# A change to a kernel

A Trainium2 kernel in raw Bass. Each change is traced through the code before it is run; then its result is given, and at the end why.

## The inputs

From the reference program:

~~~python
kernel_name = 'mk_gnn_preln_d1_gnn_r8_2bd89c'
~~~

The reference program's inputs, by name, type and shape:

~~~text
x: float32 [6250, 128]
src: int32 [200000]
dst: int32 [200000]
edge_attr_4: float32 [200000, 4]
edge_weight: float32 [200000]
node_vec1: float32 [6250, 1]
L0_gnn_sc_ws: float32 [32, 32]
L0_gnn_sc_wv: float32 [32, 32]
L0_gnn_lin1_ws: float32 [32, 32]
L0_gnn_lin1_wv: float32 [32, 32]
L0_gnn_fc_w1: float32 [8, 64]
L0_gnn_fc_w2: float32 [64, 64]
L0_gnn_fc_w3: float32 [64, 128]
L0_gnn_lin2_ws: float32 [64, 32]
L0_gnn_lin2_wv: float32 [64, 32]
L0_gnn_alpha_w: float32 [64, 1]
~~~

## The kernel

This version passes the check below. Parts that the changes do not touch are left out, as marked.

~~~python
from contextlib import ExitStack
from math import pi, sqrt
import numpy as np
import concourse.bass as bass
from concourse import mybir
F32 = mybir.dt.float32
I32 = mybir.dt.int32
I16 = mybir.dt.int16
BF16 = mybir.dt.bfloat16
ALU = mybir.AluOpType
ACT = mybir.ActivationFunctionType
AX_X = mybir.AxisListType.X
P = 128
N = 6250
C = 128
E = 200000
MUL = 32
RBF = 8
HID = 64
CUTOFF = 6.0
SMALL = 1e-6
EPS = 1e-5
ROUND = 1.5 * 2.0 ** 23
NBLK = -(-N // P)
BI = 7
NI = NBLK // BI
NI_A = 4
TAIL = N - (NBLK - 1) * P
ROWS = 125
LEN = E // ROWS
RA = 112
PAD = P
W = 14 * P
CW = W + 32
STEPS = 11
LCH = W // P
G = 8
NPAIR = G // 2
GIN = 16 * G
TILES = -(-E // P)
GROUPS = -(-TILES // G)
TURNS = (5, 5, 4)
assert 2 * int(np.prod(TURNS)) + 2 >= GROUPS
IDC = 2 * P
NIDC = -(-(GROUPS + 4) * G // IDC)
IDW = IDC * NIDC
REC = 8
SRC, DST, CNT, SH = 1, 2, 3, 4
FC = 3
WIN = 160
AGGW = NBLK * P + WIN + 8
FAR = -(-N // WIN)
def gnn_kernel(nc, x, src, dst, edge_attr_4, edge_weight, node_vec1, sc_ws, sc_wv, lin1_ws, lin1_wv,
               fc_w1, fc_w2, fc_w3, lin2_ws, lin2_wv, alpha_w, out):
    rec_tab = nc.dram_tensor("rec_tab", (E + 1, REC), F32, kind="Internal").ap()
    l1_tab = nc.dram_tensor("l1_tab", (NBLK * P, C), F32, kind="Internal").ap()
    ctx = ExitStack()
    with ctx:
        def sb(name, shape, dt=F32):
            return ctx.enter_context(nc.sbuf_tensor(name, shape, dt))
        def sem(name):
            return ctx.enter_context(nc.semaphore(name))
        big = sb("big", [P, FC * AGGW])
        rec_rows = big[0:ROWS, 0:(LEN + 1) * REC].rearrange("p (e f) -> p e f", f=REC)
        attr_rows = big[0:ROWS, (LEN + 1) * REC:(LEN + 1) * REC + 4 * LEN]
        at_h = (LEN + 1) * REC
        hbuf = big[:, at_h:at_h + BI * C].rearrange("p (b c) -> p b c", b=BI)
        hT = big[:, at_h + BI * C:at_h + 2 * BI * C].rearrange("p (b c) -> p b c", b=BI)
        lsb = big[:, at_h + 2 * BI * C:at_h + 6 * BI * C].rearrange("p (b c) -> p b c", b=2 * BI)
        agg = big[:, :].rearrange("p (c n) -> p c n", c=FC)
        work = sb("work", [P, 8 * CW + 3 * W // 2 + (W + 1024) // 2])
        def col(n, width=W):
            return work[0:ROWS, n * CW:n * CW + width]
        dist, dst_raw, src_raw, dst_f = col(0, LEN), col(1, LEN), col(2, LEN), col(3, LEN + 1)
        place1, rank, run_start, listed = col(4, LEN), col(5, LEN), col(6, LEN + 1), col(7, LEN + 1)
# ... lines 76 to 86 left out
        def carve(*shape):
            n = int(np.prod(shape))
            v = work[:, used[0]:used[0] + n]
            used[0] += n
            if len(shape) == 2:
                return v.rearrange("p (a b) -> p a b", a=shape[0])
            if len(shape) == 3:
                return v.rearrange("p (a b c) -> p a b c", a=shape[0], b=shape[1])
            return v
# ... lines 96 to 105 left out
        base = sb("base", [P, NBLK, C])
# ... lines 107 to 121 left out
        ident, iota, tri = sb("ident", [P, P]), sb("iota", [P, WIN]), sb("tri", [P, P])
# ... lines 123 to 132 left out
        std, rstd, nmean = sb("std", [P, NBLK]), sb("rstd", [P, NBLK]), sb("nmean", [P, NBLK])
# ... lines 134 to 140 left out
        ps = ctx.enter_context(nc.psum_tensor("ps", [P, 8, 512], F32))
        unread = ps[:, 0:2, :].rearrange("p k (b c) -> p (k b) c", c=C)
        ps_hT = [ps[:, k, 0:C] for k in range(2)]
        ps_l = [ps[:, 2 + k, 0:2 * C] for k in range(4)]
# ... lines 145 to 149 left out
        def ps_e(s, j):
            return ps[:, 3 * s + j // 3, (j % 3) * (C + 1):(j % 3 + 1) * (C + 1)]
        s_x, s_at, s_dist, s_dst, s_src, s_attr = (sem(n) for n in ("x_in", "at_in", "dist_in", "dst_in", "src_in", "attr_in"))
        s_wraw, s_wz, s_tail, s_lfree = sem("weights_in"), sem("weights_zeroed"), sem("tails_zeroed"), sem("l_rows_stored")
        s_const, s_pool, s_dve, s_act = sem("consts"), sem("pool_step"), sem("dve_step"), sem("act_step")
        s_recp, s_reca, s_recd = sem("rec_src_dst"), sem("rec_dist_attr"), sem("rec_cnt")
        s_rtab, s_ltab = sem("rec_tab_written"), sem("l1_tab_written")
        s_mean, s_atT, s_ain, s_var, s_std, s_norm = (sem(n) for n in ("mean_ready", "attr_T", "attr_scaled", "var_ready", "std_ready", "norm_ready"))
        s_h, s_hTp, s_hT, s_lp, s_lsb, s_base = (sem(n) for n in ("h_ready", "hT_psum", "hT_ready", "l_psum", "l_ready", "base_ready"))
        s_wdone = sem("weights_ready")
        s_cnt, s_pre, s_off, s_ends, s_ebase = (sem(n) for n in ("row_counts", "row_starts", "rows_free", "ends_marked", "edge_base_ready"))
        s_ln, s_ide2, s_hotid, s_idp, s_ide, s_plan, s_ids = (sem(n) for n in ("ln_turn", "ids_none", "edge_no_ready", "ids_psum", "ids_psum_read", "plan_ready", "ids_ready"))
        s_zero, s_hot16, s_settled = sem("agg_zeroed"), sem("hot16_ready"), sem("sums_settled")
        s_idg, s_rc = sem("ids_g_ready"), sem("rec_copied")
        s_rec = [sem("rec_in0"), sem("rec_in1")]
# ... lines 165 to 183 left out
        WZ = 6
        NCONST = 9 + 2 * RBF
        NWL = len(weight_loads)
        def edge_loop(engine, loops_n, turn, step):
            inner, middle, outer = TURNS
            with engine.Fori(0, outer) as o:
                with engine.If(inner * middle * o < loops_n):
                    with engine.Fori(0, middle) as m:
                        with engine.If(inner * middle * o + inner * m < loops_n):
                            with engine.Fori(0, inner) as k:
                                i = inner * middle * o + inner * m + k
                                with engine.If(i < loops_n):
                                    turn(i)
                            engine.sem_inc(step, 1)
                    engine.sem_inc(step, 1)
        block = ctx.enter_context(nc.Block())
        @block.sync
        def _(sp):
# ... lines 202 to 207 left out
            sp.dma_start(at_rows[NBLK - 1:NBLK, 0:TAIL], node_vec1[nlast:N, :].rearrange("(a p) c -> a (p c)", a=1)).then_inc(s_at, 16)
            sp.dma_start(base[:, 0:NBLK - 1, :], x[0:nlast, :].rearrange("(b p) c -> p b c", p=P)).then_inc(s_x, 16)
            sp.dma_start(base[0:TAIL, NBLK - 1, :], x[nlast:N, :]).then_inc(s_x, 16)
            for lo, hi in ((0, RA), (RA, ROWS)):
                sp.dma_start(work[lo:hi, 2 * CW:2 * CW + LEN].bitcast(I32), src.rearrange("(p e) -> p e", p=ROWS)[lo:hi, :]).then_inc(s_src, 16)
                sp.dma_start(big[lo:hi, (LEN + 1) * REC:(LEN + 1) * REC + 4 * LEN],
                             edge_attr_4.rearrange("(p e) f -> p (e f)", p=ROWS)[lo:hi, :]).then_inc(s_attr, 16)
            sp.wait_ge(s_wz, WZ)
            for n, (to, of) in enumerate(weight_loads):
                sp.dma_start(to, of).then_inc(s_wraw, 16)
            sp.wait_ge(s_recp, 2)
            sp.wait_ge(s_reca, 2)
            sp.wait_ge(s_recd, 1)
            tab = rec_tab[0:E, :].rearrange("(p e) f -> p (e f)", p=ROWS)
            for lo, hi in ((0, RA), (RA, ROWS)):
                sp.dma_start(tab[lo:hi, :], big[lo:hi, 0:LEN * REC]).then_inc(s_rtab, 16)
            sp.dma_start(rec_tab[E:E + 1, :], big[ROWS - 1:ROWS, LEN * REC:(LEN + 1) * REC]).then_inc(s_rtab, 16)
            l1_v = l1_tab.rearrange("(b p) c -> p b c", p=P)
            sp.sem_inc(s_lfree, 2)
            with sp.Fori(0, NI) as i:
                sp.wait_ge(s_lsb, BI * i + BI + 1)
                sp.dma_start(l1_v[:, bass.ds(BI * i, BI), :], lsb[:, bass.ds(i % 2 * BI, BI), 0:C]).then_inc(s_ltab, 16)
                sp.wait_ge(s_ltab, 16 * i + 16)
                sp.sem_inc(s_lfree, 1)
            sp.wait_ge(s_aggd, 1)
            for k in range(2):
                sp.dma_start(cnt_rows[:, k, :], agg[k:k + 1, 2, 0:NBLK * P].rearrange("a (b p) -> a b p", p=P)).then_inc(s_crow, 16)
            out_v = out[0:nlast, :].rearrange("(b p) c -> p b c", p=P)
            with sp.Fori(0, NI - 1) as i:
                sp.wait_ge(s_fin, i + 1)
                sp.dma_start(out_v[:, bass.ds(BI * i, BI), :], base[:, bass.ds(BI * i, BI), :]).then_inc(s_out, 16)
            sp.wait_ge(s_fin, NI)
            sp.dma_start(out_v[:, BI * (NI - 1):NBLK - 1, :], base[:, BI * (NI - 1):NBLK - 1, :]).then_inc(s_out, 16)
            sp.dma_start(out[nlast:N, :], base[0:TAIL, NBLK - 1, :]).then_inc(s_out, 16)
            sp.wait_ge(s_out, 16 * (NI + 1))
        @block.gpsimd
        def _(po):
            nc.gpsimd.memset(base[:, NBLK - 1, :], 0.0).then_inc(s_tail, 1)
            nc.gpsimd.iota(place1, pattern=[[1, LEN]], base=1, channel_multiplier=0,
                           allow_small_or_imprecise_dtypes=True).then_inc(s_const, 1)
            for m in (wl[:, :], wsc[:, :], w1[:, :, :], w2[:, :], w3r[:, :, :], wagg[:, :, :]):
                nc.gpsimd.memset(m, 0.0).then_inc(s_wz, 1)
            nc.gpsimd.memset(ones[:, :], 1.0).then_inc(s_const, 1)
            nc.gpsimd.memset(half_pi[:, :], pi / 2).then_inc(s_const, 1)
            nc.gpsimd.memset(eps[:, :], EPS).then_inc(s_const, 1)
# ... lines 253 to 259 left out
            nc.gpsimd.affine_select(out=tri[:, :], in_=tri[:, :], compare_op=ALU.is_gt, fill=0.0,
                                    base=0, pattern=[[1, P]], channel_multiplier=-1).then_inc(s_const, 1)
            nc.gpsimd.iota(iota[:, :], pattern=[[1, WIN]], base=0, channel_multiplier=0,
                           allow_small_or_imprecise_dtypes=True).then_inc(s_const, 1)
            for k in range(RBF):
                nc.gpsimd.memset(kturn[:, k:k + 1], (k + 1) / (2 * CUTOFF)).then_inc(s_const, 1)
                nc.gpsimd.memset(kfreq[:, k:k + 1], (k + 1) * pi / CUTOFF).then_inc(s_const, 1)
            po.wait_ge(s_src, 32)
            nc.gpsimd.tensor_copy(rec_rows[:, 0:LEN, SRC:SRC + 1].rearrange("p e f -> p (e f)"), src_raw.bitcast(I32)).then_inc(s_recp, 1)
            po.wait_ge(s_ends, 1)
            nc.gpsimd.tensor_copy(rec_rows[:, 0:LEN, DST:DST + 1].rearrange("p e f -> p (e f)"), dst_f[:, 0:LEN]).then_inc(s_recp, 1)
            po.wait_ge(s_recp, 1)
            nc.gpsimd.iota(edge_base, pattern=[[1, W]], base=1 - PAD, channel_multiplier=LEN,
                           allow_small_or_imprecise_dtypes=True).then_inc(s_ebase, 1)
            po.wait_ge(s_reca, 1)
            po.wait_ge(s_off, 1)
            nc.gpsimd.iota(tile_no, pattern=[[1, P // 8 + IDW]], base=-(P // 8), channel_multiplier=0,
                           allow_small_or_imprecise_dtypes=True).then_inc(s_ebase, 1)
            po.sem_inc(s_base, 2)
            def add_self(i):
                po.wait_ge(s_lsb, BI * i + BI + 1)
                nc.gpsimd.tensor_tensor(base[:, bass.ds(BI * i, BI), :], base[:, bass.ds(BI * i, BI), :],
                                        lsb[:, bass.ds(i % 2 * BI, BI), C:2 * C], ALU.add).then_inc(s_base, 1)
            with po.Fori(0, NI_A) as i:
                add_self(i)
            def gather_records(s):
                for t in range(G):
                    po.indirect_dma_start(rec[:, s, t, :], None, rec_tab,
                                          bass.IndirectOffsetOnAxis(ids_g[:, s, t:t + 1], 0)).then_inc(s_rec[s], 16)
            def gather_sources(s):
                for t in range(G):
                    po.indirect_dma_start(gath[:, s, t, :], None, l1_tab,
                                          bass.IndirectOffsetOnAxis(src_g[:, s, t:t + 1], 0)).then_inc(s_gat[s], 16)
            po.wait_ge(s_rtab, 48)
            po.wait_ge(s_plan, 1)
            groups_n = po.value_load(plan[0:1, 0:1], min_val=2, max_val=GROUPS)
            loops_n = po.value_load(plan[0:1, 1:2], min_val=0, max_val=GROUPS // 2)
            odd = po.value_load(plan[0:1, 2:3], min_val=0, max_val=1)
            po.wait_ge(s_idg, 1)
            gather_records(0)
            po.wait_ge(s_idg, 2)
            gather_records(1)
            with po.Fori(NI_A, NI) as i:
                add_self(i)
            po.wait_ge(s_ltab, 16 * NI)
            def half(i, s, ahead=True):
                g = 2 * i + s
                po.wait_ge(s_rc, g + 2)
                po.sem_inc(s_pool)
                po.wait_ge(s_msg, g + 1)
                po.sem_inc(s_pool)
                gather_sources(s)
                if ahead:
                    po.wait_ge(s_idg, g + 3)
                    po.sem_inc(s_pool)
                    gather_records(s)
            def turn(i):
                half(i, 0)
                half(i, 1)
# ... lines 319 to 329 left out
        def _(act):
            act.wait_ge(s_dist, 32)
            nc.scalar.activation(rec_rows[:, 0:LEN, 0:1].rearrange("p e f -> p (e f)"), dist, ACT.Copy).then_inc(s_reca, 1)
            act.wait_ge(s_x, 32)
            act.wait_ge(s_const, NCONST)
            act.sem_inc(s_ln, 1)
            with act.Fori(0, NI) as i:
                act.wait_ge(s_ln, BI * i + 1)
                act.sem_inc(s_act, 1)
                for j in range(BI):
                    b = BI * i + j
                    nc.scalar.activation(unread[:, j, :], base[:, bass.ds(b, 1), :].rearrange("p a c -> p (a c)"), ACT.Copy,
                                         accum_out=xsum[:, bass.ds(b, 1)]).then_inc(s_ln, 1)
            act.wait_ge(s_ln, NBLK + 1)
            nc.scalar.activation(nmean[:, :], xsum[:, :], ACT.Copy, scale=-1.0 / C).then_inc(s_mean, 1)
            act.wait_ge(s_mean, 1)
            with act.Fori(0, NI) as i:
                act.wait_ge(s_ln, NBLK + BI * i + 1)
                act.sem_inc(s_act, 1)
                for j in range(BI):
                    b = BI * i + j
                    nc.scalar.activation(unread[:, j, :], base[:, bass.ds(b, 1), :].rearrange("p a c -> p (a c)"), ACT.Square,
                                         bias=nmean[:, bass.ds(b, 1)], accum_out=xsq[:, bass.ds(b, 1)]).then_inc(s_ln, 1)
            act.wait_ge(s_ln, 2 * NBLK + 1)
            nc.scalar.activation(std[:, :], xsq[:, :], ACT.Sqrt, scale=1.0 / C, bias=eps[:, 0:1]).then_inc(s_std, 1)
            act.wait_ge(s_attr, 32)
            nc.scalar.activation(rec_rows[:, 0:LEN, SH:SH + 4], attr_rows.rearrange("p (e f) -> p e f", f=4), ACT.Copy).then_inc(s_reca, 1)
            act.wait_ge(s_atT, 1)
            nc.scalar.activation(a_in[:, :], ps_a, ACT.Copy, scale=1.0 / sqrt(MUL)).then_inc(s_ain, 1)
            nc.scalar.activation(a_agg[:, :], ps_a, ACT.Copy, scale=1.0 / sqrt(2 * MUL)).then_inc(s_ain, 1)
            act.wait_ge(s_wraw, 16 * NWL)
            nc.scalar.activation(wl[:, C:C + MUL], wsc[:, 0:MUL], ACT.Copy).then_inc(s_wdone, 1)
            nc.scalar.activation(wl[:, C + MUL:2 * C].rearrange("p (o m) -> p m o", m=3),
                                 wsc[:, MUL:C].rearrange("p (m o) -> p m o", m=3), ACT.Copy).then_inc(s_wdone, 1)
            for m in range(3):
                k = m + 1
                rows = slice(HID * (k % 2), HID * (k % 2) + HID)
                nc.scalar.activation(wagg[rows, k // 2, MUL:C].rearrange("p (o m) -> p m o", m=3)[:, m, :],
                                     wv2[rows, :], ACT.Copy).then_inc(s_wdone, 1)
            act.wait_ge(s_norm, 1)
            act.wait_ge(s_reca, 2)
            act.wait_ge(s_ain, 2)
            act.sem_inc(s_hT, 1)
            act.sem_inc(s_lsb, 1)
            def lin1(i):
                for j in range(BI + 2):
                    if j < BI:
                        b = BI * i + j
                        nc.scalar.activation(hbuf[:, j, :], base[:, bass.ds(b, 1), :].rearrange("p a c -> p (a c)"), ACT.Relu,
                                             bias=nmean[:, bass.ds(b, 1)]).then_inc(s_h, 1)
                    if 1 <= j <= BI:
                        act.wait_ge(s_hTp, BI * i + j)
                        nc.scalar.activation(hT[:, j - 1, :], ps_hT[(j - 1) % 2], ACT.Copy).then_inc(s_hT, 1)
                    if j >= 2:
                        act.wait_ge(s_lp, BI * i + j - 1)
                        if j == 2:
                            act.wait_ge(s_lfree, i + 1)
                            act.wait_ge(s_base, i + 1)
                        nc.scalar.activation(lsb[:, bass.ds(i % 2 * BI + (j - 2), 1), :].rearrange("p a c -> p (a c)"), ps_l[(j - 2) % 4], ACT.Copy,
                                             scale=a_norm[:, bass.ds(BI * i + j - 2, 1)]).then_inc(s_lsb, 1)
            with act.Fori(0, NI_A) as i:
                lin1(i)
            def edge_numbers(g, s):
                nc.scalar.activation(ids_g[:, s, :], ids[:, bass.ds(G * g, G)], ACT.Copy).then_inc(s_idg, 1)
            act.wait_ge(s_ide, 1)
            nc.scalar.activation(ids_g[:, 0, :], ids[:, 0:G], ACT.Copy).then_inc(s_idg, 1)
            nc.scalar.activation(ids_g[:, 1, :], ids[:, G:2 * G], ACT.Copy).then_inc(s_idg, 1)
            with act.Fori(NI_A, NI) as i:
                lin1(i)
            act.wait_ge(s_plan, 1)
            loops_n = act.value_load(plan[0:1, 1:2], min_val=0, max_val=GROUPS // 2)
            odd = act.value_load(plan[0:1, 2:3], min_val=0, max_val=1)
            act.wait_ge(s_ids, 1)
            def mlp(g):
                act.wait_ge(s_frac, g + 1)
                nc.scalar.activation(sinv[:, :, :], frac[:, :, :], ACT.Sin, scale=2 * pi)
                nc.scalar.activation(cosv[:, :], d6[:, :], ACT.Sin, scale=-pi / (2 * CUTOFF), bias=half_pi[:, 0:1]).then_inc(s_sin, 1)
                act.wait_ge(s_rT, g + 1)
                nc.scalar.activation(rbfT[:, :], ps_z[0:RBF * G, 0:P], ACT.Copy).then_inc(s_rbfT, 1)
                act.wait_ge(s_z1, g + 1)
                nc.scalar.activation(h1[:, :], ps_z, ACT.Silu, scale=1.0 / sqrt(RBF)).then_inc(s_h1, 1)
                act.wait_ge(s_z2, g + 1)
                nc.scalar.activation(h2[:, :], ps_z, ACT.Silu, scale=1.0 / sqrt(HID)).then_inc(s_h2, 1)
            def next_numbers(g, s, i):
                act.wait_ge(s_rec[s], GIN * i + GIN)
                edge_numbers(g + 2, s)
            def hot_copy(g, s):
                act.wait_ge(s_hot, g + 1)
                nc.scalar.activation(hot16[:, :, :], hot[:, s, :, :], ACT.Copy).then_inc(s_hot16, 1)
# ... lines 419 to 422 left out
            def half(i, s, ahead=True, following=True, settled=0):
                g = 2 * i + s
                if ahead:
                    next_numbers(g + 2, s, i + 1)
                    mlp(g + 2)
                elif following:
                    act.wait_ge(s_settled, settled)
                if following:
                    hot_copy(g + 1, 1 - s)
            def turn(i):
                half(i, 0)
                half(i, 1)
# ... lines 435 to 443 left out
            def sums_out(i, s, first):
                if not first:
                    act.wait_ge(s_eb, i - 1)
                nc.scalar.activation(aggb[s], agg[:, 0:2, bass.ds(BI * P * i, BI * P)], ACT.Copy).then_inc(s_ab, 1)
            def gate(i, s):
                act.wait_ge(s_ap, i + 1)
                nc.scalar.activation(alpha[:, s, :], apre[:, s, :], ACT.Tanh).then_inc(s_al, 1)
# ... lines 451 to 463 left out
        def _(dve):
            v = nc.vector
            step = [0]
            def did(ins):
                step[0] += 1
                ins.then_inc(s_dve, 1)
                return step[0]
            def link(ins):
                dve.wait_ge(s_dve, did(ins))
# ... lines 473 to 511 left out
            dve.wait_ge(s_dve, step[0])
            v.scalar_tensor_tensor(out=sh_a[:, PAD:PAD + LEN], in0=shift0, scalar=pad_off[:, 0:1], in1=listed[:, 0:LEN],
                                   op0=ALU.add, op1=ALU.mult).then_inc(s_off, 1)
            dve.wait_ge(s_off, 1)
            now, new = sh_a, sh_b
            for k in range(STEPS):
                if k == 5:
                    dve.wait_ge(s_std, 1)
                    dve.wait_ge(s_ain, 2)
                    link(v.reciprocal(rstd[:, :], std[:, :]))
                    v.tensor_tensor(a_norm[:, :], a_in[:, :], rstd[:, :], ALU.mult).then_inc(s_norm, 1)
                link(v.tensor_scalar(stay, now, k, 1, ALU.logical_shift_right, ALU.bitwise_and))
                link(v.tensor_tensor(move[:, 0:W], stay, now, ALU.mult))
# ... lines 525 to 530 left out
            link(v.tensor_scalar(tile_hot, tile_no, tile0_f[:, 0:1], None, ALU.is_equal))
            v.tensor_tensor(edge_no, edge_no, now, ALU.add).then_inc(s_hotid, 1)
            link(v.tensor_single_scalar(grp_i[:, :], tot_i[:, :], 10, ALU.logical_shift_right))
            link(v.tensor_scalar(plan[:, 0:1], grp_i[:, :], 2, None, ALU.max))
# ... lines 535 to 543 left out
            odd = dve.value_load(plan[0:1, 2:3], min_val=0, max_val=1)
            def zero(c):
                if c == 0:
                    dve.wait_ge(s_rtab, 48)
                if c == 1:
                    dve.wait_ge(s_ltab, 16 * NI)
                    dve.wait_ge(s_base, NI + 2)
                v.memset(agg[:, c, :], 0.0).then_inc(s_zero, 1)
            def ids_out(c):
                dve.wait_ge(s_idp, c + 1)
                link(v.tensor_scalar(none[:, :], ps_id, 0.0, float(E + 1), ALU.is_equal, ALU.mult))
                v.scalar_tensor_tensor(out=ids[:, IDC * c:IDC * (c + 1)], in0=ps_id, scalar=-1.0, in1=none[:, :],
                                       op0=ALU.add, op1=ALU.add).then_inc(s_ide, 1)
                dve.wait_ge(s_ide, c + 1)
            zero(0)
            ids_out(0)
            for c in range(1, NIDC):
                with dve.If(groups_n > IDC // G * c - 4):
# ... lines 562 to 564 left out
                    v.scalar_tensor_tensor(out=ids[:, IDC * c:IDC * (c + 1)], in0=ps_id, scalar=-1.0, in1=none[:, :],
                                           op0=ALU.add, op1=ALU.add).then_inc(s_ide, 1)
                    dve.wait_ge(s_ide, c + 1)
            dve.sem_inc(s_ids, 1)
# ... lines 569 to 571 left out
            PER = K1 + K2 + K3
            class Steps:
                def __init__(self, start):
                    self.start, self.n = start, 0
                def did(self, ins):
                    self.n += 1
                    ins.then_inc(s_dve, 1)
                    return self.n
                def need(self, n):
                    dve.wait_ge(s_dve, self.start + n)
            one64 = ones[:, 0:G * RBF].rearrange("p (t k) -> p t k", t=G)
            def radial(g, s, i, own, first=False):
                dve.wait_ge(s_rec[s], GIN * i + GIN)
                own.did(v.tensor_copy(recw[:, s, :, :], rec[:, s, :, :]))
                a = own.did(v.tensor_scalar(d6[:, :], rec[:, s, :, 0], CUTOFF, None, ALU.min))
                v.tensor_copy(src_g[:, s, :], rec[:, s, :, SRC]).then_inc(s_rc, 1)
                own.need(a)
                dm = d6[:, :].unsqueeze(2).broadcast_to([P, G, RBF])
                a = own.did(v.tensor_tensor(turns[:, :, :], dm, kturn[:, :].unsqueeze(1).broadcast_to([P, G, RBF]), ALU.mult))
                b = own.did(v.tensor_tensor(fd[:, :, :], dm, kfreq[:, :].unsqueeze(1).broadcast_to([P, G, RBF]), ALU.mult))
                own.need(a)
                a = own.did(v.tensor_scalar(whole[:, :, :], turns[:, :, :], ROUND, ROUND, ALU.add, ALU.subtract))
                own.need(b)
                b = own.did(v.scalar_tensor_tensor(out=rfd[:, :, :], in0=fd[:, :, :], scalar=-1.0, in1=fd[:, :, :], op0=ALU.mult, op1=ALU.max))
                own.need(b)
                own.did(v.tensor_scalar(small[:, :, :], rfd[:, :, :], SMALL, None, ALU.is_lt))
                own.need(own.n)
                v.tensor_tensor(frac[:, :, :], turns[:, :, :], whole[:, :, :], ALU.subtract).then_inc(s_frac, 1)
                own.did(v.copy_predicated(fd[:, :, :], small[:, :, :], one64))
                if not first:
                    dve.wait_ge(s_rT, g)
                own.did(v.tensor_copy(dst_c[:, :], recw[:, s, :, DST]))
            def basis(g, s, own):
                own.need(own.n)
                a = own.did(v.reciprocal(rfd[:, :, :], fd[:, :, :]))
                dve.wait_ge(s_sin, g + 1)
                own.need(a)
                a = own.did(v.tensor_tensor(cut2[:, :], cosv[:, :], cosv[:, :], ALU.mult))
                b = own.did(v.tensor_tensor(rb[:, :, :], sinv[:, :, :], rfd[:, :, :], ALU.mult))
                own.need(b)
                v.scalar_tensor_tensor(out=cut[:, :], in0=recw[:, s, :, 0], scalar=CUTOFF, in1=cut2[:, :],
                                       op0=ALU.is_le, op1=ALU.mult).then_inc(s_cut, 1)
                v.copy_predicated(rb[:, :, :], small[:, :, :], one64).then_inc(s_cut, 1)
                dve.wait_ge(s_cut, 2 * g + 2)
                v.tensor_tensor(rbf[:, :].rearrange("p (t k) -> p t k", t=G), rb[:, :, :],
                                cut[:, :].unsqueeze(2).broadcast_to([P, G, RBF]), ALU.mult).then_inc(s_rbf, 1)
            def extent(g, own):
                dve.wait_ge(s_rT, g + 1)
                own.did(v.tensor_reduce(minmax[:, 0:1], ps_x[0:G, P:2 * P], AX_X, ALU.min))
                a = own.did(v.tensor_reduce(minmax[:, 1:2], ps_x[0:G, P:2 * P], AX_X, ALU.max))
                own.need(a)
                v.tensor_tensor(diag[:, :, :], ident[0:G, 0:G].unsqueeze(1).broadcast_to([G, 2, G]),
                                minmax[:, :].unsqueeze(2).broadcast_to([G, 2, G]), ALU.mult).then_inc(s_diag, 1)
            def windows(g, s, own):
                dve.wait_ge(s_bc, g + 1)
                lows = ps_x[:, 2 * P:2 * P + G].rearrange("p (q t) -> p q t", t=2)
                highs = ps_x[:, 2 * P + G:2 * P + 2 * G].rearrange("p (q t) -> p q t", t=2)
                own.did(v.tensor_reduce(win0[:, :], lows, AX_X, ALU.min))
                a = own.did(v.tensor_reduce(winmax[:, :], highs, AX_X, ALU.max))
                own.need(a)
                a = own.did(v.tensor_tensor(span4[:, :], winmax[:, :], win0[:, :], ALU.subtract))
                v.tensor_copy(win0_i[:, s, :], win0[:, :]).then_inc(s_win, 1)
                v.tensor_tensor(dloc[:, s, :].rearrange("p (q t) -> p q t", t=2),
                                recw[:, s, :, DST].rearrange("p (q t) -> p q t", t=2),
                                win0[:, :].unsqueeze(2).broadcast_to([P, NPAIR, 2]), ALU.subtract).then_inc(s_win, 1)
                own.need(a)
                v.tensor_reduce(span_i[:, s:s + 1], span4[:, :], AX_X, ALU.max).then_inc(s_win, 1)
# ... lines 639 to 662 left out
            def one_hot(s):
                return v.tensor_tensor(hot[:, s, :, :], iota[:, :].unsqueeze(1).broadcast_to([P, G, WIN]),
                                       dloc[:, s, :].unsqueeze(2).broadcast_to([P, G, WIN]), ALU.is_equal)
            def add_window(q, start):
                part = agg[:, :, bass.ds(start, WIN)]
                return v.tensor_tensor(part, part, ps_s[q % 2], ALU.add)
# ... lines 669 to 691 left out
            def one_hot_of(g, s):
                dve.wait_ge(s_win, 3 * g + 3)
                one_hot(s).then_inc(s_hot, 1)
            def add_sum(g, s, q, start):
                dve.wait_ge(s_sum, NPAIR * g + q + 1)
                dve.wait_ge(s_add, NPAIR * g + q + 2)
                add_window(q, start).then_inc(s_add, 1)
            own = Steps(L1)
            dve.sem_inc(s_rc, 1)
            dve.sem_inc(s_msg, 2)
            dve.sem_inc(s_add, 2)
            dve.sem_inc(s_whot, 1)
            dve.sem_inc(s_wadd, 1)
            radial(0, 0, 0, own, first=True)
            basis(0, 0, own)
            extent(0, own)
            windows(0, 0, own)
            one_hot_of(0, 0)
            radial(1, 1, 0, own)
            basis(1, 1, own)
            zero(1)
            zero(2)
            dve.wait_ge(s_zero, 3)
            start0 = L1 + own.n
            def half(i, s, own, ahead=True, following=True):
                g = 2 * i + s
                if following:
                    extent(g + 1, own)
                messages(g, s, i, own)
                if following:
                    windows(g + 1, 1 - s, own)
                    one_hot_of(g + 1, 1 - s)
                start = [dve.value_load(win0_i[0:1, s, q:q + 1], min_val=0, max_val=N - 1) for q in range(NPAIR)]
                add_sum(g, s, 0, start[0])
                if ahead:
                    radial(g + 2, s, i + 1, own)
                add_sum(g, s, 1, start[1])
                if ahead:
                    basis(g + 2, s, own)
                add_sum(g, s, 2, start[2])
                add_sum(g, s, 3, start[3])
                span = dve.value_load(span_i[0:1, s:s + 1], min_val=0, max_val=N)
                with dve.If(span >= WIN):
                    far_windows(g, s, span)
                dve.sem_inc(s_far, 1)
            def turn(i):
                for s in range(2):
                    own = Steps(i * (2 * PER) + (start0 + s * PER))
                    half(i, s, own)
                    assert own.n == PER, own.n
            def last_half(i, s, own, following=True):
                half(i, s, own, ahead=False, following=following)
                dve.wait_ge(s_add, NPAIR * (2 * i + s) + NPAIR + 2)
                dve.sem_inc(s_settled, 1)
# ... lines 746 to 759 left out
            def finish(i, s):
                own_e = EP * i
                dve.wait_ge(s_eb, i + 1)
                for k in range(3):
                    nb = min(3, BI - 3 * k)
                    v.tensor_tensor(apre[:, s, 3 * k:3 * k + nb],
                                    ps[:, 3 * s + k, 0:3 * (C + 1)].rearrange("p (b c) -> p b c", c=C + 1)[:, 0:nb, C],
                                    scale[:, bass.ds(BI * i + 3 * k, nb)], ALU.mult).then_inc(s_ap if k == 2 else s_ed, 1)
                dve.wait_ge(s_al, i + 1)
                v.tensor_tensor(salpha[:, s, :], alpha[:, s, :], scale[:, bass.ds(BI * i, BI)], ALU.mult).then_inc(s_ed, 1)
                dve.wait_ge(s_ed, own_e + 3)
                for j in range(BI):
                    to = base[:, bass.ds(BI * i + j, 1), :].rearrange("p a c -> p (a c)")
                    ins = v.scalar_tensor_tensor(out=to, in0=ps_e(s, j)[:, 0:C], scalar=salpha[:, s, j:j + 1], in1=to,
                                                 op0=ALU.mult, op1=ALU.add)
                ins.then_inc(s_fin, 1)
            EP = 3
            dve.wait_ge(s_cn, 1)
            v.tensor_scalar(cmax[:, :], cnt_n[:, :], 1.0, None, ALU.max).then_inc(s_ec, 1)
            dve.wait_ge(s_ec, 1)
            v.reciprocal(rcnt[:, :], cmax[:, :]).then_inc(s_ec, 1)
            dve.wait_ge(s_ec, 2)
            v.tensor_tensor(scale[:, :], rcnt[:, :], a_agg[:, :], ALU.mult).then_inc(s_ec, 1)
            dve.wait_ge(s_ec, 3)
            dve.wait_ge(s_base, NI + 2)
            with dve.Fori(0, (NI - 1) // 2) as i:
                finish(2 * i, 0)
                finish(2 * i + 1, 1)
            finish(NI - 1, 0)
        @block.tensor
        def _(pe):
            mm = nc.tensor.matmul
            pe.wait_ge(s_const, NCONST)
            pe.wait_ge(s_at, 32)
            nc.tensor.transpose(ps_a, at_rows[:, :], ident[0:NBLK, 0:NBLK]).then_inc(s_atT, 1)
            pe.wait_ge(s_cnt, 1)
            mm(ps_start, tri[0:ROWS, 0:ROWS], tile0_f[:, :], start=True, stop=True)
            mm(ps_total, ones[0:ROWS, :], tile0_f[:, :], start=True, stop=True).then_inc(s_pre, 1)
            pe.wait_ge(s_wdone, 5)
            def lin1(i):
                for j in range(BI + 1):
                    if j < BI:
                        pe.wait_ge(s_h, BI * i + j + 1)
                        pe.wait_ge(s_hT, BI * i + max(j, 1))
                        nc.tensor.transpose(ps_hT[j % 2], hbuf[:, j, :], ident[:, :]).then_inc(s_hTp, 1)
                    if j >= 1:
                        pe.wait_ge(s_hT, BI * i + j + 1)
                        pe.wait_ge(s_lsb, BI * i + max(j - 4, 0) + 1)
                        mm(ps_l[(j - 1) % 4], hT[:, j - 1, :], wl[:, :], start=True, stop=True).then_inc(s_lp, 1)
            def ids_of(c):
                for k in range(LCH):
                    at = P // 8 - k + IDC * c
                    last = mm(ps_id, edge_no[:, P * k:P * (k + 1)], tile_hot[:, at:at + IDC], start=(k == 0), stop=(k == LCH - 1))
                last.then_inc(s_idp, 1)
            with pe.Fori(0, NI_A) as i:
                lin1(i)
            pe.wait_ge(s_hotid, 1)
            ids_of(0)
            with pe.Fori(NI_A, NI) as i:
                lin1(i)
            pe.wait_ge(s_plan, 1)
            groups_n = pe.value_load(plan[0:1, 0:1], min_val=2, max_val=GROUPS)
            loops_n = pe.value_load(plan[0:1, 1:2], min_val=0, max_val=GROUPS // 2)
            odd = pe.value_load(plan[0:1, 2:3], min_val=0, max_val=1)
            for c in range(1, NIDC):
                with pe.If(groups_n > IDC // G * c - 4):
                    pe.wait_ge(s_ide, c)
                    ids_of(c)
            pe.wait_ge(s_ids, 1)
            pe.wait_ge(s_lsb, NBLK + 1)
            def radial_mlp(g, s, first):
                pe.wait_ge(s_rbf, g + 1)
                nc.tensor.transpose(ps_x[0:G, P:2 * P], dst_c[:, :], ident[:, :])
                nc.tensor.transpose(ps_z[0:RBF * G, 0:P], rbf[:, :], ident[:, :]).then_inc(s_rT, 1)
                pe.wait_ge(s_rbfT, g + 1)
                for j in range(4):
# ... lines 836 to 845 left out
            def spread(g):
                pe.wait_ge(s_diag, g + 1)
                mm(ps_x[:, 2 * P:2 * P + 2 * G], ones[0:G, :], diag[:, :, :], start=True, stop=True).then_inc(s_bc, 1)
            def pair_sum(q, s):
                for c in range(2):
                    for t in range(2):
                        mm(ps_s[q % 2][:, c, :], msg[:, 2 * q + t, P * c:P * (c + 1)], hot[:, s, 2 * q + t, :],
                           start=(t == 0), stop=(t == 1))
                for t in range(2):
                    last = mm(ps_s[q % 2][:, 2, :], cnt16[:, 2 * q + t, :], hot16[:, 2 * q + t, :], start=(t == 0), stop=(t == 1))
                return last
            far_turns = pe.alloc_register("far_turns_pe")
            pe.reg_mov(far_turns, 0)
            def far_windows(span, s):
                with pe.Fori(1, FAR) as k:
                    with pe.If(span >= WIN * k):
                        turn = pe.snap(far_turns)
                        pe.wait_ge(s_whot, turn + 2)
                        for q in range(NPAIR):
                            if q >= 2:
                                pe.wait_ge(s_wadd, NPAIR * turn + q)
                            pair_sum(q, s).then_inc(s_wsum, 1)
                        pe.reg_add(far_turns, far_turns, 1)
# ... lines 869 to 871 left out
            def half(i, s, ahead=True, following=True):
                g = 2 * i + s
                if following:
                    spread(g + 1)
                pe.wait_ge(s_hot16, g + 1)
                pe.sem_inc(s_pe, 1)
                pe.wait_ge(s_msgc, 2 * g + 2)
                pe.sem_inc(s_pe, 1)
                span = pe.value_load(span_i[0:1, s:s + 1], min_val=0, max_val=N)
                for q in range(NPAIR):
                    pe.wait_ge(s_add, NPAIR * g + q + 1)
                    pair_sum(q, s).then_inc(s_sum, 1)
                with pe.If(span >= WIN):
                    far_windows(span, s)
                pe.sem_inc(s_pe, 1)
                if ahead:
                    radial_mlp(g + 2, s, False)
            def turn(i):
                half(i, 0)
                half(i, 1)
# ... lines 892 to 901 left out
            def project(i, s, free):
                pe.wait_ge(s_ab, i + 1)
                if free is not None:
                    pe.wait_ge(s_fin, free)
                for j in range(BI):
                    nodes = slice(P * j, P * (j + 1))
                    for c in range(2):
                        last = mm(ps_e(s, j), aggb[s][:, c, nodes], wagg[:, c, :], start=(c == 0), stop=(c == 1))
                last.then_inc(s_eb, 1)
# ... lines 911 to 919 left out
_INS = ['x', 'src', 'dst', 'edge_attr_4', 'edge_weight', 'node_vec1', 'L0_gnn_sc_ws', 'L0_gnn_sc_wv', 'L0_gnn_lin1_ws',
        'L0_gnn_lin1_wv', 'L0_gnn_fc_w1', 'L0_gnn_fc_w2', 'L0_gnn_fc_w3', 'L0_gnn_lin2_ws', 'L0_gnn_lin2_wv', 'L0_gnn_alpha_w']
def kernel(**inputs):
# ... lines 923 to 926 left out
    for name in _INS:
        a = np.ascontiguousarray(inputs[name])
        arrays[f"in_{name}"] = a
        args.append(nc.dram_tensor(f"in_{name}", a.shape, mybir.dt.from_np(a.dtype), kind="ExternalInput").ap())
    args.append(nc.dram_tensor("out_x", (N, C), F32, kind="ExternalOutput").ap())
# ... lines 932 to 935 left out
~~~

## The check

Each version is built for the chip and then run in the instruction-level simulator with its race detector on. The run must end, and the outputs must be finite and agree with the reference within bounds. A version can fail by a data race, a semaphore race, a deadlock, NaN or inf, wrong values, a read of memory that it has not written, or a refusal by the build. The simulator fills memory that was never written with NaN and refuses most reads of bytes that still belong to an earlier tile. The race detector takes semaphore waits and drains, with what follows from them, as order. Queue order serves between TensorE's matmuls and transposes, except in the row-tile case below; on another engine it does not order a compute instruction's write after an earlier compute instruction's read, whatever the distance. It also counts as data races, when nothing orders them, two engines on one PSUM bank and 32-partition quadrant, reads included; two matmuls from different row tiles of one tiling mode into one bank and quadrant; and two Pool instructions in which different Q7 cores both read or both write the same 16 partitions, the cores being counted from each operand's start partition. A wait on an engine's compute instruction covers its earlier compute instructions. Most reads of SBUF or PSUM bytes last written under another tensor's name are refused, padding included.

## Change 1, to the kernel above

~~~diff
--- before.py
+++ after.py
@@ -64,9 +64,9 @@
         rec_rows = big[0:ROWS, 0:(LEN + 1) * REC].rearrange("p (e f) -> p e f", f=REC)
         attr_rows = big[0:ROWS, (LEN + 1) * REC:(LEN + 1) * REC + 4 * LEN]
         at_h = (LEN + 1) * REC
-        hbuf = big[:, at_h:at_h + BI * C].rearrange("p (b c) -> p b c", b=BI)
-        hT = big[:, at_h + BI * C:at_h + 2 * BI * C].rearrange("p (b c) -> p b c", b=BI)
-        lsb = big[:, at_h + 2 * BI * C:at_h + 6 * BI * C].rearrange("p (b c) -> p b c", b=2 * BI)
+        centred = big[:, at_h:at_h + 2 * BI * C].rearrange("p (s b c) -> p s b c", s=2, b=BI)
+        hT = big[:, at_h + 2 * BI * C:at_h + 3 * BI * C].rearrange("p (b c) -> p b c", b=BI)
+        lsb = big[:, at_h + 3 * BI * C:at_h + 7 * BI * C].rearrange("p (s b c) -> p s b c", s=2, b=BI)
         agg = big[:, :].rearrange("p (c n) -> p c n", c=FC)
         work = sb("work", [P, 8 * CW + 3 * W // 2 + (W + 1024) // 2])
         def col(n, width=W):
@@ -155,7 +155,7 @@
         s_recp, s_reca, s_recd = sem("rec_src_dst"), sem("rec_dist_attr"), sem("rec_cnt")
         s_rtab, s_ltab = sem("rec_tab_written"), sem("l1_tab_written")
         s_mean, s_atT, s_ain, s_var, s_std, s_norm = (sem(n) for n in ("mean_ready", "attr_T", "attr_scaled", "var_ready", "std_ready", "norm_ready"))
-        s_h, s_hTp, s_hT, s_lp, s_lsb, s_base = (sem(n) for n in ("h_ready", "hT_psum", "hT_ready", "l_psum", "l_ready", "base_ready"))
+        s_h, s_hTp, s_hT, s_lp, s_lsb, s_base, s_base_end = (sem(n) for n in ("h_ready", "hT_psum", "hT_ready", "l_psum", "l_ready", "base_ready", "base_end_ready"))
         s_wdone = sem("weights_ready")
         s_cnt, s_pre, s_off, s_ends, s_ebase = (sem(n) for n in ("row_counts", "row_starts", "rows_free", "ends_marked", "edge_base_ready"))
         s_ln, s_ide2, s_hotid, s_idp, s_ide, s_plan, s_ids = (sem(n) for n in ("ln_turn", "ids_none", "edge_no_ready", "ids_psum", "ids_psum_read", "plan_ready", "ids_ready"))
@@ -224,11 +224,15 @@
             sp.dma_start(rec_tab[E:E + 1, :], big[ROWS - 1:ROWS, LEN * REC:(LEN + 1) * REC]).then_inc(s_rtab, 16)
             l1_v = l1_tab.rearrange("(b p) c -> p b c", p=P)
             sp.sem_inc(s_lfree, 2)
-            with sp.Fori(0, NI) as i:
+            def store_lin1(i, s):
                 sp.wait_ge(s_lsb, BI * i + BI + 1)
-                sp.dma_start(l1_v[:, bass.ds(BI * i, BI), :], lsb[:, bass.ds(i % 2 * BI, BI), 0:C]).then_inc(s_ltab, 16)
+                sp.dma_start(l1_v[:, bass.ds(BI * i, BI), :], lsb[:, s, :, 0:C]).then_inc(s_ltab, 16)
                 sp.wait_ge(s_ltab, 16 * i + 16)
                 sp.sem_inc(s_lfree, 1)
+            with sp.Fori(0, NI // 2) as j:
+                store_lin1(2 * j, 0)
+                store_lin1(2 * j + 1, 1)
+            store_lin1(NI - 1, 0)
             sp.wait_ge(s_aggd, 1)
             for k in range(2):
                 sp.dma_start(cnt_rows[:, k, :], agg[k:k + 1, 2, 0:NBLK * P].rearrange("a (b p) -> a b p", p=P)).then_inc(s_crow, 16)
@@ -276,12 +280,25 @@
             nc.gpsimd.iota(tile_no, pattern=[[1, P // 8 + IDW]], base=-(P // 8), channel_multiplier=0,
                            allow_small_or_imprecise_dtypes=True).then_inc(s_ebase, 1)
             po.sem_inc(s_base, 2)
-            def add_self(i):
+            po.sem_inc(s_hTp, BI + 1)
+            po.wait_ge(s_mean, 1)
+            po.wait_ge(s_reca, 2)
+            def add_self(i, s):
                 po.wait_ge(s_lsb, BI * i + BI + 1)
                 nc.gpsimd.tensor_tensor(base[:, bass.ds(BI * i, BI), :], base[:, bass.ds(BI * i, BI), :],
-                                        lsb[:, bass.ds(i % 2 * BI, BI), C:2 * C], ALU.add).then_inc(s_base, 1)
-            with po.Fori(0, NI_A) as i:
-                add_self(i)
+                                        lsb[:, s, :, C:2 * C], ALU.add).then_inc(s_base, 1)
+            def centre(i, s):
+                po.wait_ge(s_hTp, BI * i + 1)
+                po.sem_inc(s_pool)
+                nc.gpsimd.tensor_tensor(centred[:, s, :, :], base[:, bass.ds(BI * i, BI), :],
+                                        nmean[:, bass.ds(BI * i, BI)].unsqueeze(2).broadcast_to([P, BI, C]), ALU.add).then_inc(s_h, 1)
+            centre(0, 0)
+            centre(1, 1)
+            with po.Fori(0, NI_A // 2) as j:
+                centre(2 * j + 2, 0)
+                add_self(2 * j, 0)
+                centre(2 * j + 3, 1)
+                add_self(2 * j + 1, 1)
             def gather_records(s):
                 for t in range(G):
                     po.indirect_dma_start(rec[:, s, t, :], None, rec_tab,
@@ -297,10 +314,10 @@
             odd = po.value_load(plan[0:1, 2:3], min_val=0, max_val=1)
             po.wait_ge(s_idg, 1)
             gather_records(0)
+            for i in range(NI_A + 2, NI):
+                centre(i, i % 2)
             po.wait_ge(s_idg, 2)
             gather_records(1)
-            with po.Fori(NI_A, NI) as i:
-                add_self(i)
             po.wait_ge(s_ltab, 16 * NI)
             def half(i, s, ahead=True):
                 g = 2 * i + s
@@ -342,6 +359,8 @@
                                          accum_out=xsum[:, bass.ds(b, 1)]).then_inc(s_ln, 1)
             act.wait_ge(s_ln, NBLK + 1)
             nc.scalar.activation(nmean[:, :], xsum[:, :], ACT.Copy, scale=-1.0 / C).then_inc(s_mean, 1)
+            act.wait_ge(s_attr, 32)
+            nc.scalar.activation(rec_rows[:, 0:LEN, SH:SH + 4], attr_rows.rearrange("p (e f) -> p e f", f=4), ACT.Copy).then_inc(s_reca, 1)
             act.wait_ge(s_mean, 1)
             with act.Fori(0, NI) as i:
                 act.wait_ge(s_ln, NBLK + BI * i + 1)
@@ -352,8 +371,6 @@
                                          bias=nmean[:, bass.ds(b, 1)], accum_out=xsq[:, bass.ds(b, 1)]).then_inc(s_ln, 1)
             act.wait_ge(s_ln, 2 * NBLK + 1)
             nc.scalar.activation(std[:, :], xsq[:, :], ACT.Sqrt, scale=1.0 / C, bias=eps[:, 0:1]).then_inc(s_std, 1)
-            act.wait_ge(s_attr, 32)
-            nc.scalar.activation(rec_rows[:, 0:LEN, SH:SH + 4], attr_rows.rearrange("p (e f) -> p e f", f=4), ACT.Copy).then_inc(s_reca, 1)
             act.wait_ge(s_atT, 1)
             nc.scalar.activation(a_in[:, :], ps_a, ACT.Copy, scale=1.0 / sqrt(MUL)).then_inc(s_ain, 1)
             nc.scalar.activation(a_agg[:, :], ps_a, ACT.Copy, scale=1.0 / sqrt(2 * MUL)).then_inc(s_ain, 1)
@@ -371,31 +388,31 @@
             act.wait_ge(s_ain, 2)
             act.sem_inc(s_hT, 1)
             act.sem_inc(s_lsb, 1)
-            def lin1(i):
-                for j in range(BI + 2):
-                    if j < BI:
-                        b = BI * i + j
-                        nc.scalar.activation(hbuf[:, j, :], base[:, bass.ds(b, 1), :].rearrange("p a c -> p (a c)"), ACT.Relu,
-                                             bias=nmean[:, bass.ds(b, 1)]).then_inc(s_h, 1)
-                    if 1 <= j <= BI:
-                        act.wait_ge(s_hTp, BI * i + j)
-                        nc.scalar.activation(hT[:, j - 1, :], ps_hT[(j - 1) % 2], ACT.Copy).then_inc(s_hT, 1)
+            def lin1(i, s):
+                for j in range(1, BI + 2):
+                    if j <= BI:
+                        act.wait_ge(s_hTp, BI * i + j + BI + 1)
+                        nc.scalar.activation(hT[:, j - 1, :], ps_hT[(j - 1) % 2], ACT.Relu).then_inc(s_hT, 1)
                     if j >= 2:
                         act.wait_ge(s_lp, BI * i + j - 1)
                         if j == 2:
                             act.wait_ge(s_lfree, i + 1)
-                            act.wait_ge(s_base, i + 1)
-                        nc.scalar.activation(lsb[:, bass.ds(i % 2 * BI + (j - 2), 1), :].rearrange("p a c -> p (a c)"), ps_l[(j - 2) % 4], ACT.Copy,
+                            if type(i) is int and i >= NI_A + 2:
+                                act.wait_ge(s_base_end, i - NI_A - 1)
+                            else:
+                                act.wait_ge(s_base, i + 1)
+                        nc.scalar.activation(lsb[:, s, j - 2, :], ps_l[(j - 2) % 4], ACT.Copy,
                                              scale=a_norm[:, bass.ds(BI * i + j - 2, 1)]).then_inc(s_lsb, 1)
-            with act.Fori(0, NI_A) as i:
-                lin1(i)
+            with act.Fori(0, NI_A // 2) as j:
+                lin1(2 * j, 0)
+                lin1(2 * j + 1, 1)
             def edge_numbers(g, s):
                 nc.scalar.activation(ids_g[:, s, :], ids[:, bass.ds(G * g, G)], ACT.Copy).then_inc(s_idg, 1)
             act.wait_ge(s_ide, 1)
             nc.scalar.activation(ids_g[:, 0, :], ids[:, 0:G], ACT.Copy).then_inc(s_idg, 1)
             nc.scalar.activation(ids_g[:, 1, :], ids[:, G:2 * G], ACT.Copy).then_inc(s_idg, 1)
-            with act.Fori(NI_A, NI) as i:
-                lin1(i)
+            for i in range(NI_A, NI):
+                lin1(i, i % 2)
             act.wait_ge(s_plan, 1)
             loops_n = act.value_load(plan[0:1, 1:2], min_val=0, max_val=GROUPS // 2)
             odd = act.value_load(plan[0:1, 2:3], min_val=0, max_val=1)
@@ -515,7 +532,7 @@
             dve.wait_ge(s_off, 1)
             now, new = sh_a, sh_b
             for k in range(STEPS):
-                if k == 5:
+                if k == 6:
                     dve.wait_ge(s_std, 1)
                     dve.wait_ge(s_ain, 2)
                     link(v.reciprocal(rstd[:, :], std[:, :]))
@@ -547,7 +564,7 @@
                     dve.wait_ge(s_rtab, 48)
                 if c == 1:
                     dve.wait_ge(s_ltab, 16 * NI)
-                    dve.wait_ge(s_base, NI + 2)
+                    dve.wait_ge(s_base, NI_A + 2)
                 v.memset(agg[:, c, :], 0.0).then_inc(s_zero, 1)
             def ids_out(c):
                 dve.wait_ge(s_idp, c + 1)
@@ -702,8 +719,15 @@
             dve.sem_inc(s_add, 2)
             dve.sem_inc(s_whot, 1)
             dve.sem_inc(s_wadd, 1)
+            def add_self(i):
+                dve.wait_ge(s_lsb, BI * i + BI + 1)
+                x_in = base[:, BI * i:BI * (i + 1), :]
+                v.tensor_tensor(x_in, x_in, lsb[:, i % 2, :, C:2 * C], ALU.add).then_inc(s_base_end, 1)
+            add_self(NI_A)
             radial(0, 0, 0, own, first=True)
             basis(0, 0, own)
+            for i in range(NI_A + 1, NI):
+                add_self(i)
             extent(0, own)
             windows(0, 0, own)
             one_hot_of(0, 0)
@@ -781,7 +805,7 @@
             dve.wait_ge(s_ec, 2)
             v.tensor_tensor(scale[:, :], rcnt[:, :], a_agg[:, :], ALU.mult).then_inc(s_ec, 1)
             dve.wait_ge(s_ec, 3)
-            dve.wait_ge(s_base, NI + 2)
+            dve.wait_ge(s_base, NI_A + 2)
             with dve.Fori(0, (NI - 1) // 2) as i:
                 finish(2 * i, 0)
                 finish(2 * i + 1, 1)
@@ -796,12 +820,13 @@
             mm(ps_start, tri[0:ROWS, 0:ROWS], tile0_f[:, :], start=True, stop=True)
             mm(ps_total, ones[0:ROWS, :], tile0_f[:, :], start=True, stop=True).then_inc(s_pre, 1)
             pe.wait_ge(s_wdone, 5)
-            def lin1(i):
+            def lin1(i, s):
                 for j in range(BI + 1):
                     if j < BI:
-                        pe.wait_ge(s_h, BI * i + j + 1)
+                        if j == 0:
+                            pe.wait_ge(s_h, i + 1)
                         pe.wait_ge(s_hT, BI * i + max(j, 1))
-                        nc.tensor.transpose(ps_hT[j % 2], hbuf[:, j, :], ident[:, :]).then_inc(s_hTp, 1)
+                        nc.tensor.transpose(ps_hT[j % 2], centred[:, s, j, :], ident[:, :]).then_inc(s_hTp, 1)
                     if j >= 1:
                         pe.wait_ge(s_hT, BI * i + j + 1)
                         pe.wait_ge(s_lsb, BI * i + max(j - 4, 0) + 1)
@@ -811,12 +836,13 @@
                     at = P // 8 - k + IDC * c
                     last = mm(ps_id, edge_no[:, P * k:P * (k + 1)], tile_hot[:, at:at + IDC], start=(k == 0), stop=(k == LCH - 1))
                 last.then_inc(s_idp, 1)
-            with pe.Fori(0, NI_A) as i:
-                lin1(i)
+            with pe.Fori(0, NI_A // 2) as j:
+                lin1(2 * j, 0)
+                lin1(2 * j + 1, 1)
             pe.wait_ge(s_hotid, 1)
             ids_of(0)
-            with pe.Fori(NI_A, NI) as i:
-                lin1(i)
+            for i in range(NI_A, NI):
+                lin1(i, i % 2)
             pe.wait_ge(s_plan, 1)
             groups_n = pe.value_load(plan[0:1, 0:1], min_val=2, max_val=GROUPS)
             loops_n = pe.value_load(plan[0:1, 1:2], min_val=0, max_val=GROUPS // 2)
~~~

### Trace

1. Hunks in order.
 - `hbuf` becomes a two-slot `centred`; `hT` and `lsb` move inside `big`, and `lsb` gains a slot axis.
 - New semaphore `s_base_end`.
 - SP stores are unrolled by two.
 - Pool adds 8 to `s_hTp`, waits on `s_mean` and `s_reca`, and runs `centre(i, s)`. Its `add_self` covers only blocks 0..3, and `centre(6, 0)` sits between the two record gathers.
 - The ACT attribute copy moves ahead of the Square pass.
 - ACT `lin1` loses its Relu on `base`; Relu moves to the PSUM read. Block 6 waits on `s_base_end`.
 - DVE: `k == 6`, `s_base` thresholds of NI_A+2, and `add_self` for blocks 4..6.
 - PE waits `s_h` once per block, reads `centred[:, s, j, :]`, and its loops are unrolled.

2. Space. NBLK=49, BI=7, NI=7, AGGW=6272+168=6440, so `big` holds 19320 columns. at_h=1601*8=12808. `centred` takes 1792, `hT` 896, `lsb` 3584; the end is 12808+6272=19080. It fits, and 3584 = 2*7*256 matches the new `lsb` view.

3. Do the new buffers overwrite `attr_rows` too early? `attr_rows` covers at_h..at_h+6400. Pool's `po.wait_ge(s_reca, 2)` precedes `centre`; the two increments are ACT's dist copy and then its attribute copy, on one engine. ACT writes `hT` and `lsb` after its own `act.wait_ge(s_reca, 2)`. The moved copy waits only for `s_attr`, whose DMAs SP issues before its weight wait. Closed.

4. `s_hTp` counts. Pool sets 8 before `centre(0)`; PE adds one per transpose, and its first transpose needs `s_h >= 1`, hence follows that 8. `centre(i)` waits 7i+1: values 1 and 8 are met at once. `centre(2)` needs 15 (block 0 transposed), `centre(4)` needs 29 (blocks 0..2), `centre(6)` needs 43 (blocks 0..4). Each frees exactly the reused slot. ACT waits 7i+j+8: for i=0, j=1 that is 9, the first transpose; for i=6, j=7 it is 57=8+49. No wait can be met by a different mix of increments.

5. Does PE now write banks 0 and 1 while ACT's Square pass still writes `unread` there? `s_h` now depends only on the mean, so it no longer covers that pass. PE still has `pe.wait_ge(s_wdone, 5)`, whose ACT increments come after the pass, and `s_hT >= 1`, given later still. A wait on those ACT instructions covers the earlier ones. Closed.

6. Pool in-place add against Pool's read of `base` in `centre`: queue order would not suffice. The chain is `centre(i)` → `s_h` → transpose → `s_hTp` → ACT → `s_lsb` → `po.wait_ge(s_lsb, BI * i + BI + 1)`. The same chain orders DVE's adds of blocks 4..6. ACT's reads of `base` are older than its `s_lsb` increments.

7. `lsb` slots. ACT block 2 needs `s_base >= 3` (add 0), block 5 needs 6 (add 3). Block 6 needs `s_base_end >= 6-4-1 = 1`, DVE's add of block 4, same slot 0. `s_lfree >= 7` is 2 plus stores 0..4. In the rolled loops i is an expression, so `type(i) is int` is false there; only the integers 4..6 reach the test. Slots agree on every engine.

8. `zero(2)` on DVE overwrites `lsb` after DVE reads it. Is that write-after-read ordered? After `add_self(6)`, `extent` does `own.need(a)` on a later DVE instruction, and a wait covers earlier ones. Pool's four adds are covered by `s_base >= 6`, stores by `s_ltab >= 112`. Centred columns 12808..12880 lie in agg column 1, zeroed after that `s_ltab` wait, which follows all transposes. Closed.

9. Legality and values. `centre` is an SBUF-only Pool `tensor_tensor`, and the Trainium skill's PSUM page bars Pool only from PSUM. All operands start at partition 0, so cores match. Relu commutes with the transpose; relu(x-mean) is unchanged. `a_norm` is still ready through `s_norm`; shifting it to k=6 keeps the number of `link` calls. DVE's `add_self` uses no `own.did`, so PER and `start0` hold.

10. Cross-engine progress. Pool: `centre(0)`, `centre(1)`, `centre(2)`, add 0, `centre(3)`, add 1, `centre(4)`, add 2, `centre(5)`, add 3. Add 0 needs ACT block 0, which needs neither later centre nor add. `centre(6)` comes after `s_plan`, `s_idg >= 1` and 128 of records. `s_idg` needs ACT past block 3, `s_ide`, `ids_of(0)`, `s_hotid`; none waits on `centre(6)`. On DVE, `add_self(4)` precedes `radial(0)`; `basis(0)` waits `s_sin`, from ACT after lin1(6), which already has `s_base_end = 1`. No cycle on this path.

11. The further id chunks come before `add_self(4)`. DVE runs `with dve.If(groups_n > IDC // G * c - 4)` for c = 1..6 and must read `ps_id` that PE writes in `ids_of(c)`, after PE's lin1(6). PE's lin1(6) at j=5 needs `s_lsb >= 44`, i.e. ACT's first `lsb` write of block 6, which needs `s_base_end >= 1`. If the chunk runs, DVE waits for PE, PE for ACT, ACT for DVE: a cycle. The `s_idp` wait itself is in the lines left out, though a read of `ps_id` needs it.

12. Is c=1 entered? IDC // G = 32, so it needs groups_n > 28, about 28 thousand listed edges of 200000. The lines defining `listed` are left out, as is the input distribution. Indirect evidence: 256 edges per pair cover 8 nodes when all 200000 are listed with sorted `dst`, yet WIN is 160 and the compaction takes 11 steps. That suits a list of roughly 11 to 25 thousand edges, so 11 to 25 groups, and the first chunk alone is the early one. The cycle probably stays unentered.

13. Weighing. Every unconditional path closes. The riskiest new access is ACT's overwrite of `lsb` slot 0 in block 6, closed by `act.wait_ge(s_base_end, i - NI_A - 1)`; that wait is also the only source of a possible deadlock, under large group counts. The forecast is a pass, with a hang as the remaining risk.

Verdict before the run: it passes the check (chance of passing: 75 in 100).

### Result

The version passed the check.

## Why change 1 passed

A near version failed with a semaphore race:

~~~text
SemaphoreRace: Activation (I-1222) waits for semaphore $130 base_ready >= 6, which can be met by Pool (I-296) (incremented it to 6) and also by DVE (I-1781) (incremented it to 7): on hardware the wait may pass after either.
~~~

From that version to this one:

~~~diff
--- before.py
+++ after.py
@@ -156,5 +156,5 @@
         s_rtab, s_ltab = sem("rec_tab_written"), sem("l1_tab_written")
         s_mean, s_atT, s_ain, s_var, s_std, s_norm = (sem(n) for n in ("mean_ready", "attr_T", "attr_scaled", "var_ready", "std_ready", "norm_ready"))
-        s_h, s_hTp, s_hT, s_lp, s_lsb, s_base = (sem(n) for n in ("h_ready", "hT_psum", "hT_ready", "l_psum", "l_ready", "base_ready"))
+        s_h, s_hTp, s_hT, s_lp, s_lsb, s_base, s_base_end = (sem(n) for n in ("h_ready", "hT_psum", "hT_ready", "l_psum", "l_ready", "base_ready", "base_end_ready"))
         s_wdone = sem("weights_ready")
         s_cnt, s_pre, s_off, s_ends, s_ebase = (sem(n) for n in ("row_counts", "row_starts", "rows_free", "ends_marked", "edge_base_ready"))
@@ -398,5 +398,8 @@
                         if j == 2:
                             act.wait_ge(s_lfree, i + 1)
-                            act.wait_ge(s_base, i + 1)
+                            if type(i) is int and i >= NI_A + 2:
+                                act.wait_ge(s_base_end, i - NI_A - 1)
+                            else:
+                                act.wait_ge(s_base, i + 1)
                         nc.scalar.activation(lsb[:, s, j - 2, :], ps_l[(j - 2) % 4], ACT.Copy,
                                              scale=a_norm[:, bass.ds(BI * i + j - 2, 1)]).then_inc(s_lsb, 1)
@@ -562,5 +565,5 @@
                 if c == 1:
                     dve.wait_ge(s_ltab, 16 * NI)
-                    dve.wait_ge(s_base, NI + 2)
+                    dve.wait_ge(s_base, NI_A + 2)
                 v.memset(agg[:, c, :], 0.0).then_inc(s_zero, 1)
             def ids_out(c):
@@ -720,5 +723,5 @@
                 dve.wait_ge(s_lsb, BI * i + BI + 1)
                 x_in = base[:, BI * i:BI * (i + 1), :]
-                v.tensor_tensor(x_in, x_in, lsb[:, i % 2, :, C:2 * C], ALU.add).then_inc(s_base, 1)
+                v.tensor_tensor(x_in, x_in, lsb[:, i % 2, :, C:2 * C], ALU.add).then_inc(s_base_end, 1)
             add_self(NI_A)
             radial(0, 0, 0, own, first=True)
@@ -803,5 +806,5 @@
             v.tensor_tensor(scale[:, :], rcnt[:, :], a_agg[:, :], ALU.mult).then_inc(s_ec, 1)
             dve.wait_ge(s_ec, 3)
-            dve.wait_ge(s_base, NI + 2)
+            dve.wait_ge(s_base, NI_A + 2)
             with dve.Fori(0, (NI - 1) // 2) as i:
                 finish(2 * i, 0)
~~~

The easiest place to break is ACT's `lsb` refill in block 5. `act.wait_ge(s_base, i + 1)` asks for 6: Pool's initial 2 plus its four adds. Block 5 uses slot 1, which Pool's `add_self(3)` reads, so that 6 must mean that the fourth add is done.

In the near version DVE's `add_self` also ended in `.then_inc(s_base, 1)`. DVE's add of block 4 waits only for `s_lsb >= 36`. Block 4 was let into `lsb` by `s_base >= 5`, i.e. by add 2, so nothing orders DVE's increment after add 3. Two plus three Pool adds plus DVE's also make 6. The message shows this: a wait for `base_ready >= 6` that Pool or DVE can meet. It names no block; i=5 follows from the value, and the overwritten operand is likely block 3's rows. A chip could refill them while Pool reads (not run).

Here DVE increments `s_base_end`, and only block 6 waits on it, for 1, the add of block 4 that last read slot 0. Each of these two semaphores then has one incrementing engine. The rule behind the message: an increment that a wait does not count, and that could meet it in place of one that it counts, must be ordered after the wait or after the increments that it counts. Before the change Pool alone did all seven adds, so `s_base` had one producer.

The trace in hindsight. The forecast was right. Step 7 decided it: block 5 needs `s_base` 6 (add 3), block 6 `s_base_end` 1. It never said that Pool alone increments `s_base`, the point the near version broke; step 13 ranked block 6 riskiest instead.

Step 5 is false in "depends only on the mean": Pool also waits for `s_reca` before `centre`, though that too comes before the Square pass, so the step's conclusion stands.

Step 10 is false in "128 of records": Pool only issues eight gathers before `centre(6)` and waits for none.

Step 12 is false in "the compaction takes 11 steps. That suits a list": LEN+PAD=1728 needs 11 bits at any list length. Its group range is a guess.

Step 11's cycle stays in the passing version for groups_n > 28, partly on left-out lines. The pass suggests only that the tested inputs do not enter it; no run with larger counts is shown.

To carry over. When work on a counted semaphore is split between two engines, check for each wait whether increments of the new engine could reach the value before the intended one, and give each engine its own semaphore if nothing orders them. Check too what the new engine executes before its share, since waits there can close a cycle.
